# A change to a kernel

A Trainium2 kernel in raw Bass. Each change is traced through the code before it is run; then its result is given, and at the end why.

## The inputs

From the reference program:

~~~python
kernel_name = 'mk_cond_resid_d1_seqx_r4_8652c8'
_drawn_inputs = setup_inputs
def setup_inputs(seed: int=0):
    np.random.seed(seed)
    _w = jnp.asarray
    def _rec_inputs():
        import jax
        import jax.numpy as jnp
        _rk = jax.random.key(seed)
        x = 0.0001044 + 1 * jax.random.normal(jax.random.fold_in(_rk, 1), (32, 256, 256), jnp.float32)
        _lenS = 256 - jax.random.randint(jax.random.fold_in(_rk, 7), (32,), 0, max(1, 256 // 4) + 1, jnp.int32)
        _lenS2 = 256 - jax.random.randint(jax.random.fold_in(_rk, 8), (32,), 0, max(1, 256 // 4) + 1, jnp.int32)
        cond_1024 = 0.00141218 + 0.997886 * jax.random.normal(jax.random.fold_in(_rk, 11), (32, 256), jnp.float32)
        return (x, cond_1024)
    x, cond_1024 = _rec_inputs()
    def _L0_cond_setup():
        import jax, jax.numpy as jnp
        import numpy as np
        B, T, C = (64, 128, 256)
        key = jax.random.key(seed)
        ks = jax.random.split(key, 17)
        s_in = 1.0 / np.sqrt(C)
        def lin(kw, kb, fan_in):
            s = 1.0 / np.sqrt(fan_in)
            W = jax.random.uniform(kw, (C, fan_in), jnp.float32, -s, s)
            b = jax.random.uniform(kb, (C,), jnp.float32, -s, s)
            return (W, b)
        Wxz, bxz = lin(ks[0], ks[1], C)
        Whz, bhz = lin(ks[2], ks[3], C)
        Wxr, bxr = lin(ks[4], ks[5], C)
        Whr, bhr = lin(ks[6], ks[7], C)
        Wxh, bxh = lin(ks[8], ks[9], C)
        Whh, bhh = lin(ks[10], ks[11], C)
        Whq, bhq = lin(ks[12], ks[13], C)
        X = jax.random.normal(ks[14], (B, T, C), jnp.float32)
        h0 = jax.random.normal(ks[15], (B, C), jnp.float32)
        return {'X': X, 'h0': h0, 'Wxz': Wxz, 'bxz': bxz, 'Whz': Whz, 'bhz': bhz, 'Wxr': Wxr, 'bxr': bxr, 'Whr': Whr, 'bhr': bhr, 'Wxh': Wxh, 'bxh': bxh, 'Whh': Whh, 'bhh': bhh, 'Whq': Whq, 'bhq': bhq}
    _L0_cond_all = _L0_cond_setup()
    _L0_cond_in = {k: v for k, v in _L0_cond_all.items() if k in ('Wxz', 'bxz', 'Whz', 'bhz', 'Wxr', 'bxr', 'Whr', 'bhr', 'Wxh', 'bxh', 'Whh', 'bhh', 'Whq', 'bhq')}
    del _L0_cond_all
    return {'x': x, 'cond_1024': cond_1024, 'L0_cond_Wxz': _L0_cond_in['Wxz'], 'L0_cond_bxz': _L0_cond_in['bxz'], 'L0_cond_Whz': _L0_cond_in['Whz'], 'L0_cond_bhz': _L0_cond_in['bhz'], 'L0_cond_Wxr': _L0_cond_in['Wxr'], 'L0_cond_bxr': _L0_cond_in['bxr'], 'L0_cond_Whr': _L0_cond_in['Whr'], 'L0_cond_bhr': _L0_cond_in['bhr'], 'L0_cond_Wxh': _L0_cond_in['Wxh'], 'L0_cond_bxh': _L0_cond_in['bxh'], 'L0_cond_Whh': _L0_cond_in['Whh'], 'L0_cond_bhh': _L0_cond_in['bhh'], 'L0_cond_Whq': _L0_cond_in['Whq'], 'L0_cond_bhq': _L0_cond_in['bhq']}
def setup_inputs(seed=0):
    import zlib
    import numpy as np
    out = dict(_drawn_inputs(seed))
    spreads = {}
    factors = {'L0_cond_bxz': 21.65,
     'L0_cond_Whz': 3.845,
     'L0_cond_bhz': 23.279,
     'L0_cond_Wxr': 8.0,
     'L0_cond_bxr': 64.0,
     'L0_cond_Whr': 40.972,
     'L0_cond_bhr': 64.0,
     'L0_cond_bxh': 3.155,
     'L0_cond_bhh': 3.53}
    for name, (base, spread) in spreads.items():
        noise = np.random.default_rng([zlib.crc32(name.encode()), seed]).standard_normal(out[name].shape)
        drawn = base * np.exp(spread * noise) if base else spread * noise
        out[name] = jnp.asarray(drawn.astype(out[name].dtype))
    for name, factor in factors.items():
        out[name] = (out[name] * factor).astype(out[name].dtype)
    return out
~~~

## The kernel

This version passes the check below.

~~~python
import concourse.bass as bass
from concourse import mybir
from contextlib import ExitStack
B = 32
T = 256
C = 256
P = 128
K = C // P
NQ = P // B
CS = 2
NC = T // CS
W = CS * B
SLOTS = 2 * CS
NIT = NC // 2
PAD = 2
DMA = 16
R, N, Z = range(3)
WARM = 60
AHEAD = [((1, 0),)] + [((0, 0), (1, 0), (1, 1))] * (SLOTS - 1)
def gru_kernel(nc, xt, xr, h0t, wx, whz, whr, whh, whq, bx, bh, bq, out):
    fp32 = mybir.dt.float32
    bf16 = mybir.dt.bfloat16
    ALU = mybir.AluOpType
    ACT = mybir.ActivationFunctionType
    ctx = ExitStack()
    with ctx:
        def sb(name, shape, dt=fp32):
            return ctx.enter_context(nc.sbuf_tensor(name, shape, dt))
        def banks(name, n):
            return ctx.enter_context(nc.psum_tensor(name, [P, n, 512], fp32))
        def sem(name):
            return ctx.enter_context(nc.semaphore(name))
        wx_sb = sb("wx_sb", [P, 3, K, C])
        whz_sb = sb("whz_sb", [P, K, C])
        whr_sb = sb("whr_sb", [P, K, C])
        whh_sb = sb("whh_sb", [P, K, C])
        whq_sb = sb("whq_sb", [P, K, C])
        bx_sb = sb("bx_sb", [P, K, 3])
        bh_sb = sb("bh_sb", [P, K, 3])
        b_sb = sb("b_sb", [P, K, 3])
        bq_sb = sb("bq_sb", [P, P])
        ones_sb = sb("ones_sb", [P, P], bf16)
        act_warm = sb("act_warm", [1, 1])
        res_seen = sb("res_seen", [1, 1])
        xt_sb = sb("xt_sb", [P, 2, K, W])
        xres_sb = sb("xres_sb", [P, 2, P])
        o_sb = sb("o_sb", [P, 2, P])
        h_sb = sb("h_sb", [P, K, SLOTS, B])
        r_sb = sb("r_sb", [P, K, B])
        rh_sb = sb("rh_sb", [P, K, B])
        z_sb = sb("z_sb", [P, K, B])
        zh_sb = sb("zh_sb", [P, K, B])
        c_sb = sb("c_sb", [P, K, B])
        u_sb = sb("u_sb", [P, K, B])
        r_ps = banks("r_ps", K)
        c_ps = banks("c_ps", K)
        z_ps = [banks(f"z_ps{p}", 1) for p in range(2)]
        y_ps = [banks(f"y_ps{p}", 1) for p in range(2)]
        s_wx = [sem(f"s_wx{gate}") for gate in (R, N, Z)]
        s_whz = sem("s_whz")
        s_whr = sem("s_whr")
        s_whh = sem("s_whh")
        s_whq = sem("s_whq")
        s_b = sem("s_b")
        s_bq = sem("s_bq")
        s_init = sem("s_init")
        s_xt = [sem(f"s_xt{p}") for p in range(2)]
        s_rows = [sem(f"s_rows{p}") for p in range(2)]
        s_ones = sem("s_ones")
        s_warm = sem("s_warm")
        s_bias = sem("s_bias")
        s_seed0 = sem("s_seed0")
        s_seed_r = sem("s_seed_r")
        s_seed_c = sem("s_seed_c")
        s_seed_z = sem("s_seed_z")
        s_seed_y = sem("s_seed_y")
        s_xt_used = sem("s_xt_used")
        s_r_ps = [sem(f"s_r_ps{o}") for o in range(K)]
        s_z_ps = sem("s_z_ps")
        s_c_ps = [sem(f"s_c_ps{o}") for o in range(K)]
        s_y_ps = sem("s_y_ps")
        s_r = [sem(f"s_r{o}") for o in range(K)]
        s_z = sem("s_z")
        s_c = [sem(f"s_c{o}") for o in range(K)]
        s_rh = [sem(f"s_rh{k}") for k in range(K)]
        s_u = [sem(f"s_u{k}") for k in range(K)]
        s_h = [sem(f"s_h{k}") for k in range(K)]
        s_zh = sem("s_zh")
        s_res = sem("s_res")
        block = ctx.enter_context(nc.Block())
        @block.sync
        def _(sp):
            sp.dma_start(xt_sb[:, 0], xt[PAD]).then_inc(s_xt[0], DMA)
            sp.dma_start(wx_sb[:, R], wx[R]).then_inc(s_wx[R], DMA)
            sp.dma_start(wx_sb[:, Z], wx[Z]).then_inc(s_wx[Z], DMA)
            sp.dma_start(whz_sb[:], whz).then_inc(s_whz, DMA)
            sp.dma_start(xt_sb[:, 1], xt[PAD + 1]).then_inc(s_xt[1], DMA)
            sp.dma_start(whq_sb[:], whq).then_inc(s_whq, DMA)
            for p in range(2):
                sp.dma_start(xres_sb[:, p], xr[p]).then_inc(s_rows[p], DMA)
            with sp.Fori(0, NIT) as i:
                for p in range(2):
                    c = i * 2 + p
                    sp.wait_ge(s_xt_used, c + 1)
                    sp.dma_start(xt_sb[:, p], xt[c + 2 + PAD]).then_inc(s_xt[p], DMA)
                    sp.wait_ge(s_res, c * CS + 2 * CS)
                    sp.dma_start(out[c], o_sb[:, p]).then_inc(s_rows[p], DMA)
                    sp.dma_start(xres_sb[:, p], xr[c + PAD]).then_inc(s_rows[p], DMA)
            for p in range(2):
                sp.wait_ge(s_res, (NC + p + 2) * CS)
                sp.dma_start(out[NC + p], o_sb[:, p]).then_inc(s_rows[p], DMA)
            for p in range(2):
                sp.wait_ge(s_xt[p], DMA * (NIT + 1))
                sp.wait_ge(s_rows[p], DMA * 2 * (NIT + 1))
        @block.scalar
        def _(act):
            act.dma_start(bx_sb[:], bx).then_inc(s_b, DMA)
            act.dma_start(bh_sb[:], bh).then_inc(s_b, DMA)
            act.dma_start(wx_sb[:, N], wx[N]).then_inc(s_wx[N], DMA)
            act.dma_start(h_sb[:, :, SLOTS - 1], h0t).then_inc(s_init, DMA)
            act.dma_start(whr_sb[:], whr).then_inc(s_whr, DMA)
            act.dma_start(whh_sb[:], whh).then_inc(s_whh, DMA)
            act.dma_start(bq_sb[:], bq).then_inc(s_bq, DMA)
            act.wait_ge(s_ones, 1)
            nc.scalar.activation(act_warm[:], ones_sb[0:1, 0:1], ACT.Sigmoid)
            def seed(ps, gate):
                return nc.scalar.copy(ps, b_sb[:, :, gate:gate + 1].to_broadcast([P, K, W]))
            def z_view(p):
                return z_ps[p][:, 0, 0:K * W].rearrange("p (o c) -> p o c", o=K)
            def seed_y(p):
                return nc.scalar.copy(y_ps[p][:, 0, 0:P], bq_sb[:])
            act.wait_ge(s_bias, 1)
            act.wait_ge(s_warm, 1)
            seed(c_ps[:, :, 0:W], N).then_inc(s_seed0, 1)
            seed(r_ps[:, :, 0:W], R).then_inc(s_seed0, 1)
            seed(z_view(0), Z).then_inc(s_seed0, 1)
            seed(c_ps[:, :, W:2 * W], N).then_inc(s_seed_c, CS)
            seed(z_view(1), Z).then_inc(s_seed_z, CS)
            act.wait_ge(s_bq, DMA)
            seed_y(1).then_inc(s_seed_y, CS)
            with act.Fori(0, NIT) as i:
                for u in range(SLOTS):
                    t = i * SLOTS + u
                    p, s = divmod(u, CS)
                    here = slice(B * u, B * u + B)
                    for o in range(K):
                        act.wait_ge(s_r_ps[o], t + 1)
                        nc.scalar.activation(r_sb[:, o], r_ps[:, o, here], ACT.Sigmoid).then_inc(s_r[o], 1)
                    if s == 0:
                        seed(r_ps[:, :, W * (1 - p):W * (1 - p) + W], R).then_inc(s_seed_r, CS)
                    act.wait_ge(s_z_ps, t + 1)
                    nc.scalar.activation(z_sb[:], z_view(p)[:, :, B * s:B * s + B], ACT.Sigmoid).then_inc(s_z, 1)
                    if s == CS - 1:
                        act.wait_ge(s_res, t + CS)
                        seed_y(p).then_inc(s_seed_y, CS)
                    for o in range(K):
                        act.wait_ge(s_c_ps[o], t + 1)
                        nc.scalar.activation(c_sb[:, o], c_ps[:, o, here], ACT.Tanh).then_inc(s_c[o], 1)
                    if s == CS - 1:
                        act.wait_ge(s_xt[p], (i + 2) * DMA)
                        for o in range(K):
                            act.wait_ge(s_c[o], t + 1)
                        seed(c_ps[:, :, W * p:W * p + W], N).then_inc(s_seed_c, CS)
                        seed(z_view(p), Z).then_inc(s_seed_z, CS)
        @block.vector
        def _(dve):
            nc.vector.memset(ones_sb[:], 1.0).then_inc(s_ones, 1)
            dve.wait_ge(s_b, 2 * DMA)
            nc.vector.tensor_tensor(b_sb[:], bx_sb[:], bh_sb[:], ALU.add).then_inc(s_bias, 1)
            dve.wait_ge(s_init, DMA)
            for k in range(K):
                nc.vector.memset(u_sb[:, k], 0.0).then_inc(s_u[k], 1)
                nc.vector.memset(h_sb[:, k, CS], 0.0).then_inc(s_h[k], 1)
            nc.vector.memset(res_seen[:], 0.0).then_inc(s_res, CS)
            def residual(p, chunk, row_dmas):
                dve.wait_ge(s_rows[p], row_dmas)
                dve.wait_ge(s_y_ps, chunk + PAD + 1)
                nc.vector.tensor_tensor(o_sb[:, p], y_ps[p][:, 0, 0:P], xres_sb[:, p], ALU.add).then_inc(s_res, CS)
            with dve.Fori(0, NIT) as i:
                for u in range(SLOTS):
                    t = i * SLOTS + u
                    p, s = divmod(u, CS)
                    old = h_sb[:, :, (u - 1) % SLOTS]
                    new = h_sb[:, :, u]
                    for k in range(K):
                        dve.wait_ge(s_r[k], t + 1)
                        if u > 0:
                            dve.wait_ge(s_h[k], t + 1)
                        nc.vector.tensor_tensor(rh_sb[:, k], r_sb[:, k], old[:, k], ALU.mult).then_inc(s_rh[k], 1)
                    dve.wait_ge(s_z, t + 1)
                    nc.vector.tensor_tensor(zh_sb[:], z_sb[:], old, ALU.mult).then_inc(s_zh, 1)
                    for k in range(K):
                        dve.wait_ge(s_c[k], t + 1)
                        nc.vector.scalar_tensor_tensor(u_sb[:, k], z_sb[:, k], 1.0, c_sb[:, k],
                                                       ALU.subtract, ALU.mult, reverse0=True).then_inc(s_u[k], 1)
                    dve.wait_ge(s_zh, t + 1)
                    for k in range(K):
                        dve.wait_ge(s_u[k], t + 2)
                        nc.vector.tensor_tensor(new[:, k], zh_sb[:, k], u_sb[:, k], ALU.add).then_inc(s_h[k], 1)
                    if s == 0:
                        residual(p, i * 2 + p - PAD, i * (2 * DMA) + DMA)
            for p in range(2):
                residual(p, NC + p - PAD, NIT * (2 * DMA) + DMA)
        @block.tensor
        def _(pe):
            def mm(ps, weights, moving, start=False, **kw):
                return nc.tensor.matmul(ps, weights, moving, start=start, stop=False, skip_group_check=True, **kw)
            def columns(ps, cols, w, k, o, moving, start=False):
                for j in range(NQ):
                    last = mm(ps[B * j:B * j + B, cols], w[:, k, P * o + B * j:P * o + B * j + B], moving,
                              start=start, tile_position=(0, B * j))
                return last
            def x_piece(p, gate, piece):
                o, k = divmod(piece, K)
                if gate == Z:
                    ps, cols = z_ps[p][:, 0], slice(W * o, W * o + W)
                else:
                    ps, cols = (r_ps if gate == R else c_ps)[:, o], slice(W * p, W * p + W)
                return columns(ps, cols, wx_sb[:, gate], k, o, xt_sb[:, p, k])
            def y_piece(p, k):
                for j in range(NQ):
                    half, step = divmod(j, CS)
                    last = mm(y_ps[p][B * j:B * j + B, 0, 0:P], h_sb[:, k, CS * p + step], whq_sb[:, k, P * half:P * half + P],
                              tile_position=(0, B * j))
                return last
            def r_part(u, k, o, moving):
                return columns(r_ps[:, o], slice(B * u, B * u + B), whr_sb, k, o, moving)
            warm_banks = [ps[:, o] for ps in (r_ps, c_ps) for o in range(K)]
            warm_banks += [ps[p][:, 0] for ps in (z_ps, y_ps) for p in range(2)]
            pe.wait_ge(s_ones, 1)
            for n in range(WARM):
                warm = mm(warm_banks[n % len(warm_banks)][:, 0:P], ones_sb[:], ones_sb[:], start=True)
                if n == WARM - 2:
                    warm.then_inc(s_y_ps, 1)
            warm.then_inc(s_warm, 1)
            pe.wait_ge(s_xt[0], DMA)
            pe.wait_ge(s_seed0, 3)
            pe.wait_ge(s_seed_c, CS)
            for gate in (R, N, Z):
                pe.wait_ge(s_wx[gate], DMA)
                for piece in range(2 * K):
                    last = x_piece(0, gate, piece)
            last.then_inc(s_xt_used, 1)
            pe.wait_ge(s_whr, DMA)
            pe.wait_ge(s_init, DMA)
            for k, o in AHEAD[0]:
                r_part(0, k, o, h_sb[:, k, SLOTS - 1])
            pe.wait_ge(s_whz, DMA)
            pe.wait_ge(s_whh, DMA)
            pe.wait_ge(s_whq, DMA)
            pe.wait_ge(s_xt[1], DMA)
            with pe.Fori(0, NIT) as i:
                for u in range(SLOTS):
                    t = i * SLOTS + u
                    p, s = divmod(u, CS)
                    q = 1 - p
                    old = h_sb[:, :, (u - 1) % SLOTS]
                    pieces = (2 * s, 2 * s + 1)
                    if u == 0:
                        pe.wait_ge(s_u[1], t + 1)
                        r_part(u, 1, 0, u_sb[:, 1])
                        pe.wait_ge(s_h[0], t + 1)
                        r_part(u, 0, 0, old[:, 0]).then_inc(s_r_ps[0], 1)
                        r_part(u, 0, 1, old[:, 0])
                        pe.wait_ge(s_h[1], t + 1)
                        r_part(u, 1, 1, old[:, 1]).then_inc(s_r_ps[1], 1)
                    else:
                        pe.wait_ge(s_u[0], t + 1)
                        r_part(u, 0, 0, u_sb[:, 0])
                        pe.wait_ge(s_u[1], t + 1)
                        r_part(u, 1, 0, u_sb[:, 1]).then_inc(s_r_ps[0], 1)
                        r_part(u, 1, 1, u_sb[:, 1])
                        pe.wait_ge(s_h[0], t + 1)
                        r_part(u, 0, 1, old[:, 0]).then_inc(s_r_ps[1], 1)
                    if s == 0:
                        pe.wait_ge(s_seed_c, t + 1)
                    x_piece(q, N, pieces[0])
                    if u > 0:
                        pe.wait_ge(s_h[1], t + 1)
                    for o in range(K):
                        for k in range(K):
                            z_mm = columns(z_ps[p][:, 0], slice(W * o + B * s, W * o + B * s + B), whz_sb, k, o, old[:, k])
                    z_mm.then_inc(s_z_ps, 1)
                    x_piece(q, N, pieces[1])
                    if s == 0:
                        pe.wait_ge(s_seed_z, t + 1)
                    x_piece(q, Z, pieces[0])
                    for k in range(K):
                        pe.wait_ge(s_rh[k], t + 1)
                        for o in range(K):
                            c_mm = columns(c_ps[:, o], slice(B * u, B * u + B), whh_sb, k, o, rh_sb[:, k])
                            if k == K - 1:
                                c_mm.then_inc(s_c_ps[o], 1)
                    x_piece(q, Z, pieces[1])
                    if s == 0:
                        pe.wait_ge(s_seed_r, t + 1)
                    for piece in pieces:
                        x_mm = x_piece(q, R, piece)
                    if s == CS - 1:
                        x_mm.then_inc(s_xt_used, 1)
                    pe.wait_ge(s_zh, t + 1)
                    for k, o in AHEAD[(u + 1) % SLOTS]:
                        r_part((u + 1) % SLOTS, k, o, zh_sb[:, k])
                    if s == 0:
                        pe.wait_ge(s_seed_y, t + 1)
                    y_mm = y_piece(q, s)
                    if s == CS - 1:
                        y_mm.then_inc(s_y_ps, 1)
            pe.wait_ge(s_seed_y, T + 1)
            for k in range(K):
                pe.wait_ge(s_h[k], T + 1)
            for k in range(K):
                y_mm = y_piece(1, k)
            y_mm.then_inc(s_y_ps, 1)
def kernel(x, cond_1024, L0_cond_Wxz, L0_cond_bxz, L0_cond_Whz, L0_cond_bhz, L0_cond_Wxr, L0_cond_bxr,
           L0_cond_Whr, L0_cond_bhr, L0_cond_Wxh, L0_cond_bxh, L0_cond_Whh, L0_cond_bhh, L0_cond_Whq,
           L0_cond_bhq):
    import numpy as np
    import concourse.bacc as bacc
    from concourse.bass_utils import run_bass_kernel_spmd
    def contraction_first(w):
        return np.asarray(w).T.reshape(K, P, C).transpose(1, 0, 2)
    x = np.asarray(x)
    def gate_biases(*b):
        return np.stack([np.asarray(v) for v in b]).reshape(3, K, P).transpose(2, 1, 0)
    chunks = x.transpose(2, 1, 0).reshape(K, P, NC, W).transpose(2, 1, 0, 3)
    rows = x.reshape(B, NC, CS, K, P).transpose(1, 3, 2, 0, 4).reshape(NC, P, P)
    arrays = {
        "xt": np.pad(chunks, ((PAD, PAD), (0, 0), (0, 0), (0, 0))),
        "xr": np.pad(rows, ((PAD, 0), (0, 0), (0, 0))),
        "h0t": np.asarray(cond_1024).T.reshape(K, P, B).transpose(1, 0, 2),
        "wx": np.stack([contraction_first(w) for w in (L0_cond_Wxr, L0_cond_Wxh, L0_cond_Wxz)]),
        "whz": contraction_first(L0_cond_Whz),
        "whr": contraction_first(L0_cond_Whr),
        "whh": contraction_first(L0_cond_Whh),
        "whq": contraction_first(L0_cond_Whq),
        "bx": gate_biases(L0_cond_bxr, L0_cond_bxh, L0_cond_bxz),
        "bh": gate_biases(L0_cond_bhr, L0_cond_bhh, L0_cond_bhz),
        "bq": np.repeat(np.asarray(L0_cond_bhq).reshape(K, P), CS * B, axis=0),
    }
    nc = bacc.Bacc("TRN2", target_bir_lowering=False, num_devices=1)
    args, feed = [], {}
    for name, a in arrays.items():
        a = np.ascontiguousarray(a)
        feed[f"in_{name}_dram"] = a
        args.append(nc.dram_tensor(f"in_{name}_dram", a.shape, mybir.dt.from_np(a.dtype),
                                   kind="ExternalInput").ap())
    args.append(nc.dram_tensor("out_dram", (NC + PAD, P, P), mybir.dt.float32, kind="ExternalOutput").ap())
    gru_kernel(nc, *args)
    r = run_bass_kernel_spmd(nc, [feed], core_ids=[0])
    rows = r.results[0]["out_dram"][PAD:]
    return rows.reshape(NC, K, CS, B, P).transpose(3, 0, 2, 1, 4).reshape(B, T, C)
~~~

## The check

Each version is built for the chip and then run in the instruction-level simulator with its race detector on. The run must end, and the outputs must be finite and agree with the reference within bounds. A version can fail by a data race, a semaphore race, a deadlock, NaN or inf, wrong values, a read of memory that it has not written, or a refusal by the build. The simulator fills memory that was never written with NaN and refuses most reads of bytes that still belong to an earlier tile.

## Change 1, to the kernel above

~~~diff
--- before.py
+++ after.py
@@ -15,9 +15,10 @@
 PAD = 2
 DMA = 16
 R, N, Z = range(3)
-WARM = 60
+SMALL = 90
+LARGE = 16
 AHEAD = [((1, 0),)] + [((0, 0), (1, 0), (1, 1))] * (SLOTS - 1)
-def gru_kernel(nc, xt, xr, h0t, wx, whz, whr, whh, whq, bx, bh, bq, out):
+def gru_kernel(nc, xt, xr, h0t, wx, whz, whr, whh, whq, bxh, bq, out):
     fp32 = mybir.dt.float32
     bf16 = mybir.dt.bfloat16
     ALU = mybir.AluOpType
@@ -35,8 +36,7 @@
         whr_sb = sb("whr_sb", [P, K, C])
         whh_sb = sb("whh_sb", [P, K, C])
         whq_sb = sb("whq_sb", [P, K, C])
-        bx_sb = sb("bx_sb", [P, K, 3])
-        bh_sb = sb("bh_sb", [P, K, 3])
+        bxh_sb = sb("bxh_sb", [P, 2, K, 3])
         b_sb = sb("b_sb", [P, K, 3])
         bq_sb = sb("bq_sb", [P, P])
         ones_sb = sb("ones_sb", [P, P], bf16)
@@ -91,10 +91,11 @@
         @block.sync
         def _(sp):
             sp.dma_start(xt_sb[:, 0], xt[PAD]).then_inc(s_xt[0], DMA)
-            sp.dma_start(wx_sb[:, R], wx[R]).then_inc(s_wx[R], DMA)
-            sp.dma_start(wx_sb[:, Z], wx[Z]).then_inc(s_wx[Z], DMA)
-            sp.dma_start(whz_sb[:], whz).then_inc(s_whz, DMA)
+            for gate in (R, N, Z):
+                sp.dma_start(wx_sb[:, gate], wx[gate]).then_inc(s_wx[gate], DMA)
+            sp.dma_start(whh_sb[:], whh).then_inc(s_whh, DMA)
             sp.dma_start(xt_sb[:, 1], xt[PAD + 1]).then_inc(s_xt[1], DMA)
+            sp.dma_start(bq_sb[:], bq).then_inc(s_bq, DMA)
             sp.dma_start(whq_sb[:], whq).then_inc(s_whq, DMA)
             for p in range(2):
                 sp.dma_start(xres_sb[:, p], xr[p]).then_inc(s_rows[p], DMA)
@@ -114,13 +115,10 @@
                 sp.wait_ge(s_rows[p], DMA * 2 * (NIT + 1))
         @block.scalar
         def _(act):
-            act.dma_start(bx_sb[:], bx).then_inc(s_b, DMA)
-            act.dma_start(bh_sb[:], bh).then_inc(s_b, DMA)
-            act.dma_start(wx_sb[:, N], wx[N]).then_inc(s_wx[N], DMA)
+            act.dma_start(bxh_sb[:], bxh).then_inc(s_b, DMA)
             act.dma_start(h_sb[:, :, SLOTS - 1], h0t).then_inc(s_init, DMA)
             act.dma_start(whr_sb[:], whr).then_inc(s_whr, DMA)
-            act.dma_start(whh_sb[:], whh).then_inc(s_whh, DMA)
-            act.dma_start(bq_sb[:], bq).then_inc(s_bq, DMA)
+            act.dma_start(whz_sb[:], whz).then_inc(s_whz, DMA)
             act.wait_ge(s_ones, 1)
             nc.scalar.activation(act_warm[:], ones_sb[0:1, 0:1], ACT.Sigmoid)
             def seed(ps, gate):
@@ -131,12 +129,15 @@
                 return nc.scalar.copy(y_ps[p][:, 0, 0:P], bq_sb[:])
             act.wait_ge(s_bias, 1)
             act.wait_ge(s_warm, 1)
+            seed(r_ps[:, :, 0:W], R).then_inc(s_seed0, 1)
             seed(c_ps[:, :, 0:W], N).then_inc(s_seed0, 1)
-            seed(r_ps[:, :, 0:W], R).then_inc(s_seed0, 1)
             seed(z_view(0), Z).then_inc(s_seed0, 1)
+            act.wait_ge(s_xt[1], DMA)
             seed(c_ps[:, :, W:2 * W], N).then_inc(s_seed_c, CS)
             seed(z_view(1), Z).then_inc(s_seed_z, CS)
+            act.wait_ge(s_warm, 2)
             act.wait_ge(s_bq, DMA)
+            act.wait_ge(s_whq, DMA)
             seed_y(1).then_inc(s_seed_y, CS)
             with act.Fori(0, NIT) as i:
                 for u in range(SLOTS):
@@ -165,8 +166,8 @@
         @block.vector
         def _(dve):
             nc.vector.memset(ones_sb[:], 1.0).then_inc(s_ones, 1)
-            dve.wait_ge(s_b, 2 * DMA)
-            nc.vector.tensor_tensor(b_sb[:], bx_sb[:], bh_sb[:], ALU.add).then_inc(s_bias, 1)
+            dve.wait_ge(s_b, DMA)
+            nc.vector.tensor_tensor(b_sb[:], bxh_sb[:, 0], bxh_sb[:, 1], ALU.add).then_inc(s_bias, 1)
             dve.wait_ge(s_init, DMA)
             for k in range(K):
                 nc.vector.memset(u_sb[:, k], 0.0).then_inc(s_u[k], 1)
@@ -228,18 +229,25 @@
             warm_banks = [ps[:, o] for ps in (r_ps, c_ps) for o in range(K)]
             warm_banks += [ps[p][:, 0] for ps in (z_ps, y_ps) for p in range(2)]
             pe.wait_ge(s_ones, 1)
-            for n in range(WARM):
-                warm = mm(warm_banks[n % len(warm_banks)][:, 0:P], ones_sb[:], ones_sb[:], start=True)
-                if n == WARM - 2:
+            for ps in warm_banks:
+                warm = mm(ps[:, 0:P], ones_sb[:], ones_sb[:], start=True)
+            warm.then_inc(s_warm, 1)
+            spare = y_ps[1][:, 0, 2 * P:3 * P]
+            for n in range(SMALL):
+                mm(spare[0:B, 0:8], ones_sb[:, 0:B], ones_sb[:, 0:8], start=True, tile_position=(0, 0))
+            for n in range(LARGE):
+                warm = mm(spare, ones_sb[:], ones_sb[:], start=True)
+                if n == LARGE - 2:
                     warm.then_inc(s_y_ps, 1)
             warm.then_inc(s_warm, 1)
             pe.wait_ge(s_xt[0], DMA)
-            pe.wait_ge(s_seed0, 3)
-            pe.wait_ge(s_seed_c, CS)
             for gate in (R, N, Z):
+                pe.wait_ge(s_seed0, gate + 1)
                 pe.wait_ge(s_wx[gate], DMA)
-                for piece in range(2 * K):
-                    last = x_piece(0, gate, piece)
+                for o in range(K):
+                    for k in range(K):
+                        ps = z_ps[0][:, 0, W * o:W * o + W] if gate == Z else (r_ps if gate == R else c_ps)[:, o, 0:W]
+                        last = mm(ps, wx_sb[:, gate, k, P * o:P * o + P], xt_sb[:, 0, k])
             last.then_inc(s_xt_used, 1)
             pe.wait_ge(s_whr, DMA)
             pe.wait_ge(s_init, DMA)
@@ -247,8 +255,6 @@
                 r_part(0, k, o, h_sb[:, k, SLOTS - 1])
             pe.wait_ge(s_whz, DMA)
             pe.wait_ge(s_whh, DMA)
-            pe.wait_ge(s_whq, DMA)
-            pe.wait_ge(s_xt[1], DMA)
             with pe.Fori(0, NIT) as i:
                 for u in range(SLOTS):
                     t = i * SLOTS + u
@@ -334,8 +340,8 @@
         "whr": contraction_first(L0_cond_Whr),
         "whh": contraction_first(L0_cond_Whh),
         "whq": contraction_first(L0_cond_Whq),
-        "bx": gate_biases(L0_cond_bxr, L0_cond_bxh, L0_cond_bxz),
-        "bh": gate_biases(L0_cond_bhr, L0_cond_bhh, L0_cond_bhz),
+        "bxh": np.stack([gate_biases(L0_cond_bxr, L0_cond_bxh, L0_cond_bxz),
+                         gate_biases(L0_cond_bhr, L0_cond_bhh, L0_cond_bhz)], axis=1),
         "bq": np.repeat(np.asarray(L0_cond_bhq).reshape(K, P), CS * B, axis=0),
     }
     nc = bacc.Bacc("TRN2", target_bir_lowering=False, num_devices=1)
~~~

### Trace

1. The hunks in order.
   - Constants: `WARM` becomes `SMALL = 90` and `LARGE = 16`. The signature takes `bxh` in place of `bx, bh`.
   - SBUF: `bxh_sb` [P, 2, K, 3] replaces two [P, K, 3] tensors.
   - SP queue: loads wx R, N, Z, then whh, xt 1, bq, whq.
   - ACT queue: loads bxh, h0, whr, whz.
   - ACT seeds: R comes before N. New waits are `s_xt[1]`, `s_warm` 2 and `s_whq`.
   - DVE: waits `s_b` for one DMA and adds the two halves of `bxh_sb`.
   - PE warm-up: eight matmuls, then 90 small and 16 large ones into `spare` in `y_ps[1]`.
   - PE start: the waits on `s_seed0` 3 and `s_seed_c` are gone. There is one `s_seed0` wait per gate, and the matmuls are full width.
   - PE before the loop: the waits on `s_whq` and `s_xt[1]` are gone.
   - Host: `bxh` is a stack on axis 1.

2. Biases. `gate_biases` gives (128, 2, 3), and the stack on axis 1 gives (128, 2, 2, 3), which matches `bxh_sb`. One DMA raises `s_b` to 16 and DVE waits for 16. `bxh_sb[:, 0]` and `bxh_sb[:, 1]` are both [P, K, 3], the shape of `b_sb`. The SBUF total is unchanged.

3. Moved loads. Each of wx[N], whh, whz and bq is loaded once, with its own semaphore. PE waits `s_wx[gate]`, `s_whr`, `s_whz` and `s_whh`, and ACT waits `s_bq`. Neither queue's preamble waits on compute before issuing these loads, so the new ACT waits on `s_xt[1]` and `s_whq` cannot form a cycle.

4. Are `xt_sb[:, 1]` and `whq_sb` read too early now that PE's own waits are gone? The first read of xt half 1 is `x_piece(q, N, pieces[0])` at u=0, q=1, after `pe.wait_ge(s_seed_c, t + 1)`, which is 1. The first increment of `s_seed_c` follows `act.wait_ge(s_xt[1], DMA)`. The first `y_piece` waits for `s_seed_y` 1, whose first increment follows `act.wait_ge(s_whq, DMA)`. Both landings are carried through ACT.

5. Warm-up banks. r, c, z and y take 2+2+2+2 = 8 banks. The eight matmuls with `start=True` write columns 0:128 of each and set the bits there. The eighth raises `s_warm` to 1, and PE matmuls complete in program order, so ACT may seed r, c and z. PE's later warm-up touches only `y_ps[1]`, columns 256:384 (bytes 1024 to 1535), while ACT is in other banks. `seed_y(1)` waits for `s_warm` 2, raised by the last large matmul. The small operands are [128, 32] by [128, 8] into [32, 8] at column tile 0, with all 128 rows: legal.

6. Do the `start=True` matmuls into `spare` spoil `y_ps[1]` columns 0:128? By the Trainium skill's PSUM page such a matmul clears the bits of the whole bank over the quadrants it writes. Columns 0:128 therefore have clear bits when `seed_y(1)` writes them. The first `y_piece(1, 0)` at u=0 overwrites the bias and sets the bits, and `y_piece(1, 1)` at u=1 accumulates. That result is chunk -1, stored to `out[1]`, and the host keeps `[PAD:]`, from row 2. The next use of `y_ps[1]`, for chunk 1, has set bits, so seed plus matmul accumulates. The operands of chunk -1 in slots 2 and 3 are the memset and h0, both finite. The lost bias never reaches a kept row.

7. `s_y_ps` is raised at n = 14 of the large loop. `residual(0, -2, ...)` waits for 1 and reads `y_ps[0]`, written by the seventh warm matmul. The remaining large matmul is in `y_ps[1]`, so neither bytes nor bank meet. Later counts go 2, 3 and on to 129 after loop trip 63 and 130 at the tail. The final `residual(1, 127)` waits for 130.

8. Full-width x matmuls. `wx_sb[:, gate, k, P*o:P*o+P]` is [128, 128] and `xt_sb[:, 0, k]` is [128, 64]. The outputs are r or c bank o, columns 0:64, and z columns 0:64 and 64:128. The bits are set and the seeds present, so they add. `s_seed0` is raised in the order R, N, Z, matching gates 0, 1, 2 with thresholds 1, 2, 3.

9. Who else touches those banks meanwhile? At gate R, PE is in the r banks while ACT may seed c or z: different banks. At gate Z, `z_ps[0]` is seeded already, and ACT's next z seed is in `z_ps[1]`. At gate N, PE writes `c_ps[:, o, 0:W]` after `s_seed0` 2 and `s_wx[N]` 16.

10. ACT's fourth seed is `seed(c_ps[:, :, W:2 * W], N).then_inc(s_seed_c, CS)`. It covers columns 64:128 of the same two c banks, all partitions. Its predecessors are the three seeds and `act.wait_ge(s_xt[1], DMA)`. Is it ordered after PE's gate N? `s_xt[1]` is raised by the second SP load of x, which waits for nothing from PE. `s_warm` 1 precedes gate N, and `s_warm` 2 is waited on only after this seed. Is PE ordered after the seed instead? The removed `pe.wait_ge(s_seed_c, CS)` did that. The remaining `s_seed_c` wait is in the loop, after gate N. No edge exists in either direction.

11. Does timing separate them? xt 1 is issued on SP behind wx N, wx Z and whh, so gate N may already be over. Yet the DMA page of the Trainium skill says issue order on a queue does not order completion, and PE first works through the 106 warm-up matmuls after the first eight, which move gate N towards the arrival of xt 1. The bytes are disjoint, but the PSUM page says a TensorE write and a ScalarE write in one bank and quadrant collide even at disjoint columns. This pair has all four quadrants of both c banks in common.

12. The loop itself. At u=0, PE reaches `c_ps` only after `s_seed_c` 1. At u=3 of a middle trip, ACT reseeds c half 1 after `s_c`, and PE's next c write waits for `s_seed_c` t+1. The last trip is alike. Only the start-up is open.

13. Weighing. Values, counts and landings hold. The one fault found is the start-up pair in the c banks: gate N on PE against the seed of columns 64:128 on ACT, unordered since the wait was removed. It is reported if bank conflicts are judged by ordering, or if the two overlap in time. If only bytes or actual overlap count, the later arrival of xt 1 may hide it. The forecast is a PSUM bank conflict, with real doubt.

Verdict before the run: it fails with a data race (chance of passing: 42 in 100).

### Result

The version failed with a data race.

~~~text
PsumBankConflict: PSUM bank conflict (core 0): Activation WRITE(c_ps) and the earlier PE WRITE(c_ps) both use PSUM bank 2, partitions 0-31, and nothing orders them: the earlier instruction is PE instruction #120 and engine Activation is only synchronized with PE instructions through #8.
Prior Instruction I-475 :  PE Matmult out=[dt.float32@c_ps_set:[[1024, 128], [1, 64]]] in=[dt.float32@xt_sb_set+64:[[256, 128], [1, 64]], dt.float32@wx_sb_set+768:[[1536, 128], [1, 128]]] start_tensor_calc=False stop_tensor_calc=False tile_size=(128, 128) tile_position=(0, 0) 
Current Instruction I-145 : ACT TensorCopy out=[dt.float32@c_ps_set+64:[[1024, 128], [512, 2], [1, 64]]] in=[dt.float32@b_sb_set+1:[[6, 128], [3, 2], [0, 64]]]  update:S[s_seed_c]+=2
~~~

## Trying a fix

Step 10 found this fault. PE instruction #120 (I-475), a gate N matmul into columns 0:64 of `c_ps`, and ACT's seed I-145 of columns 64:128 share bank 2, and ACT is synchronized only through #8, the `s_warm` 1 matmul. The seed needs a wait that follows gate N; `s_xt_used` 1 supplies it.

~~~diff
--- before.py
+++ after.py
@@ -133,4 +133,5 @@
             seed(c_ps[:, :, 0:W], N).then_inc(s_seed0, 1)
             seed(z_view(0), Z).then_inc(s_seed0, 1)
+            act.wait_ge(s_xt_used, 1)
             act.wait_ge(s_xt[1], DMA)
             seed(c_ps[:, :, W:2 * W], N).then_inc(s_seed_c, CS)
~~~

`s_xt_used` 1 sits on the last gate Z matmul, behind all of gate N, so the seed follows both c banks' matmuls. PE needs only `s_seed0` 3 to get there, and those seeds precede the new wait: no cycle. The second increment, at u=1, follows PE's `s_seed_c` wait, hence ACT's wait. Columns 64:128 are next written after `s_seed_c` 1. A second start-up conflict that this one hid remains possible, but none shows in the code. Chance of passing: 92 in 100.

The patched version passed the check.

The pass confirms that ACT's wait for `s_xt_used` 1 orders the pair; the patched version was not run on a chip. It cures the fault with more order than needed: the seed also waits for gate Z, and so do `seed(z_view(1), Z)` and `seed_y(1)`, giving up their overlap with these matmuls. "PE needs only `s_seed0` 3" is too narrow: PE also waits for `s_ones`, `s_xt[0]` and each `s_wx[gate]`.

## Why change 1 failed

The deciding rule, in the message and the Trainium skill's PSUM page: two engines in one bank and quadrant need ordering even at disjoint columns. Before the change, `pe.wait_ge(s_seed_c, CS)` ahead of all x matmuls gave that order. On a chip, overlap would raise `PSUM_COLLISION` and could drop the ACT write; whether a given run overlaps depends on when xt 1 arrives relative to gate N on PE (not run).

The trace in hindsight. The forecast was right. Step 10 decided it, with the bank rule of step 11. The doubt in steps 11 and 13, whether the checker judges ordering or actual overlap, is settled for this check: "nothing orders them" is enough, and the PE write was the earlier one. The low certainty came from that doubt alone. The failing run did not reach the arguments on the lost `y_ps[1]` bias (step 6) and the carried landings (step 4); the patched version keeps those lines and passes, in agreement with both.

To carry over. When a start-up wait is split per bank or per gate, list every ACT or DVE access that shares a PSUM bank and 32-partition quadrant with the released matmuls, including seeds of other columns, and check that each is still ordered against them.
